# A change to a kernel

A Trainium2 kernel in Tile for eight cores. Each change is traced through the code before it is run; then its result is given, and at the end why.

## The inputs

From the reference program:

~~~python
kernel_name = 'mk_adaln_ffn_d1_seqx_r2_032373'
_drawn_inputs = setup_float32
def setup_float32(seed: int=0):
    np.random.seed(seed)
    _w = jnp.asarray
    def _rec_inputs():
        import jax
        import jax.numpy as jnp
        _rk = jax.random.key(0)
        x = -0.000125 + 0.9999 * jax.random.normal(jax.random.fold_in(_rk, 1), (2, 2048, 512), jnp.float32)
        _lenS = 2048 - jax.random.randint(jax.random.fold_in(_rk, 7), (2,), 0, max(1, 2048 // 4) + 1, jnp.int32)
        _lenS2 = 2048 - jax.random.randint(jax.random.fold_in(_rk, 8), (2,), 0, max(1, 2048 // 4) + 1, jnp.int32)
        cond_1024 = jax.random.uniform(jax.random.fold_in(_rk, 11), (2, 512), jnp.float32, 0.0, 0.999927)
        return (x, cond_1024)
    x, cond_1024 = _rec_inputs()
    def _L0_cond_setup():
        import jax, jax.numpy as jnp
        import numpy as np
        DT = 0.001
        key = jax.random.key(0)
        k1, k2 = jax.random.split(key)
        inputs = jax.random.normal(k1, (16, 1024, 512), dtype=jnp.float32)
        initial_state = jax.random.uniform(k2, (16, 512), dtype=jnp.float32)
        return {'inputs': inputs, 'initial_state': initial_state}
    _L0_cond_all = _L0_cond_setup()
    _L0_cond_in = {k: v for k, v in _L0_cond_all.items() if k in ()}
    del _L0_cond_all
    def _L0_ffn_setup():
        import jax, jax.numpy as jnp
        import numpy as np
        B, S, D = (4, 1024, 512)
        N_EXPERTS, EXPERT_SIZE = (16, 128)
        WIDTH = N_EXPERTS * EXPERT_SIZE
        key = jax.random.key(0)
        k_x, k_w1, k_w2, k_g = jax.random.split(key, 4)
        x = jax.random.normal(k_x, (B, S, D), dtype=jnp.float32)
        w1 = jax.random.normal(k_w1, (D, WIDTH), dtype=jnp.float32) / np.sqrt(D).astype(np.float32)
        b1 = jnp.zeros((WIDTH,), dtype=jnp.float32)
        w2 = jax.random.normal(k_w2, (WIDTH, D), dtype=jnp.float32) / np.sqrt(WIDTH).astype(np.float32)
        b2 = jnp.zeros((D,), dtype=jnp.float32)
        return {'x': x, 'w1': w1, 'b1': b1, 'w2': w2, 'b2': b2}
    _L0_ffn_all = _L0_ffn_setup()
    _L0_ffn_in = {k: v for k, v in _L0_ffn_all.items() if k in ('w1', 'b1', 'w2', 'b2')}
    del _L0_ffn_all
    return {'x': x, 'cond_1024': cond_1024, 'L0_ffn_w1': _L0_ffn_in['w1'], 'L0_ffn_b1': _L0_ffn_in['b1'], 'L0_ffn_w2': _L0_ffn_in['w2'], 'L0_ffn_b2': _L0_ffn_in['b2']}
def setup_float32(seed=0):
    import zlib
    import numpy as np
    out = dict(_drawn_inputs(seed))
    spreads = {'L0_ffn_b1': (0.0, 0.8), 'L0_ffn_b2': (0.0, 0.8)}
    factors = {}
    for name, (base, spread) in spreads.items():
        noise = np.random.default_rng([zlib.crc32(name.encode()), seed]).standard_normal(out[name].shape)
        drawn = base * np.exp(spread * noise) if base else spread * noise
        out[name] = jnp.asarray(drawn.astype(out[name].dtype))
    for name, factor in factors.items():
        out[name] = (out[name] * factor).astype(out[name].dtype)
    return out
def setup_inputs():
    return {k: jnp.asarray(v).astype(jnp.bfloat16) for k, v in setup_float32(0).items()}
~~~

## The kernel

This version passes the check below.

~~~python
import numpy as np
from concourse import mybir, bass
from concourse.libnrt import PhysicalAddress
from concourse.replica_groups import get_dma_mask_from_physical
from concourse.libnrt import logical_to_physical_core_id
F32 = mybir.dt.float32
BF = mybir.dt.bfloat16
I32 = mybir.dt.int32
A = mybir.AluOpType
ACTF = mybir.ActivationFunctionType
POOL = mybir.EngineType.Pool
SP = mybir.EngineType.SP
ACT = mybir.EngineType.Activation
P = 128
NT = 4
NC = 4
NJ = 16
TOK = 512
SB = 256
BLK = 16
DT2 = float(np.float32(0.001)) * 2
STAGES = [(0, 0, 512), (1, 0, 512), (2, 0, 512), (3, 0, 256), (3, 256, 256)]
def input_shard_spec():
    return {
        "x": ("core_a", None, None),
        "cond_1024": ("core_a", None),
    }
def kernel(tc, ins, outs):
    nc = tc.nc
    x, cond = ins["x"], ins["cond_1024"]
    w1, b1, w2, b2 = (ins["L0_ffn_" + k] for k in ("w1", "b1", "w2", "b2"))
    out = outs[0]
    v, g, s, pe = nc.vector, nc.gpsimd, nc.scalar, nc.tensor
    with tc.sbuf_pool(name="sb", bufs=1) as sb, tc.psum_pool(name="ps", bufs=8) as psp:
        def pst(shape=(P, 512), dt=F32):
            return psp.tile(list(shape), dt, name="ps", tag="ps")
        NS = len(STAGES)
        own, near, far = (0, 1, 0, 1), (0, 1, 1, 4), (1, 2, 0, 4)
        every_rank = tuple(range(1, 8))
        groups = [(0, 2 * (3 * 16 + 4 * 8), every_rank, (0, 1), (near, far)), (1, 3 * 16 + 4 * 8, every_rank, (2,), (near, far)),
                  (2, 3 * 16, (1, 2, 3), (3,), (near,)), (3, 4 * 8, (4, 5, 6, 7), (3,), (far,)),
                  (4, 2 * 16, (1, 2), (4,), ((0, 1, 0, 3),)), (5, 3 * 8, (4, 5, 6), (4,), ((1, 2, 0, 3),)),
                  (6, 16, (3,), (4,), ((0, 1, 3, 4),)), (7, 8, (7,), (4,), ((1, 2, 3, 4),))]
        NG = len(groups)
        land = [sb.tile([P, 8, n], BF, name=f"land{i}") for i, (t, o, n) in enumerate(STAGES)]
        every = sb.tile([P, NC, 2, 8], F32, name="every")
        with tc.collective(replica_groups=[list(range(8))], shared_outs=[every[:]] + [l[:, 1:, :] for l in land],
                           sems=NC + 1 + NG) as cc, tc.manual_schedule():
            sync_dep = mybir.DependencyInfo(mybir.DependencyClass.Sync, mybir.DependencyReason.DATA)
            flight = []
            def load(o, i, depth=6, after=None):
                d = nc.sync.dma_start(out=o, in_=i)
                if after is not None:
                    tc.add_manual_dep(d.ins, after.ins.name, sync_dep, reason="keep the DMA queues free for the exchanges")
                if len(flight) >= depth:
                    tc.add_manual_dep(d.ins, flight[-depth].ins.name, sync_dep, reason="short DMA queues for the exchange")
                flight.append(d)
            xh = [[sb.tile([P, 2, 2 * P], BF, name=f"x{k}_{h}") for h in range(2)] for k in range(2)]
            ct = sb.tile([NC, P], BF, name="ct")
            bt = sb.tile([NJ, P], BF, name="bt")
            for arm in tc.SwitchCoreId([SP]):
                kb = arm.logical % 4
                for h in range(2):
                    if h == 1:
                        nc.sync.dma_start(out=ct[:], in_=cond[0].rearrange("(j p) -> j p", p=P))
                    for k in range(2):
                        tok = h * TOK * 2 + kb * SB
                        for lo, hi in ((0, 1), (1, 2)) if h + k == 0 else ((0, 2),):
                            nc.sync.dma_start(out=xh[k][h][:, lo:hi, :], in_=x[0, tok + lo * P:tok + hi * P, 2 * k * P:2 * (k + 1) * P]
                                              .rearrange("(t p) d -> p t d", p=P))
            w1t = [sb.tile([P, 2048], BF, name=f"w1_{c}") for c in range(NC)]
            w2t = [sb.tile([P, 4, 512], BF, name=f"w2_{q}") for q in range(4)]
            b2t = sb.tile([P, 512], BF, name="b2t")
            def loadw1(c, q, after=None):
                load(w1t[c][:, q * 512:(q + 1) * 512], w1[c * P:(c + 1) * P, q * 512:(q + 1) * 512], after=after)
            for q in range(2):
                loadw1(0, q)
            dm = sb.tile([P, 512], BF, name="dm")
            v.memset(dm[:], 0.0)
            one = sb.tile([P, 1], F32, name="one")
            s.activation(one[:], dm[:, 0:1], ACTF.Relu)
            identf = sb.tile([P, P], F32, name="identf")
            ident = sb.tile([P, P], BF, name="ident")
            g.memset(identf[:], 0.0)
            g.affine_select(out=identf[:], in_=identf[:], compare_op=A.not_equal, fill=1.0, base=0,
                            pattern=[[-1, P]], channel_multiplier=1)
            g.tensor_copy(ident[:], identf[:])
            g.dma_start(out=bt[:], in_=b1.rearrange("(j p) -> j p", p=P))
            nhalf = sb.tile([P, 1], F32, name="nhalf")
            s.activation(nhalf[:], dm[:, 0:1], ACTF.Copy, bias=-0.5)
            nquart = sb.tile([P, 1], F32, name="nquart")
            s.activation(nquart[:], dm[:, 0:1], ACTF.Copy, bias=-0.25)
            rmask = sb.tile([P, 512], F32, name="rmask")
            v.memset(rmask[:], 1.0)
            v.memset(rmask[:].rearrange("p (a b) -> p a b", b=BLK)[:, :, 0:1], 0.0)
            bsx = sb.tile([P, NC, 2, SB // BLK + 1], F32, name="bsx")
            v.memset(bsx[:, :, :, 0], 0.0)
            pfx = sb.tile([P, 1 + NC * 8], F32, name="pfx")
            v.memset(pfx[:, 0:1], 0.0)
            pid = v.partition_id()
            prior = sb.tile([P, 8, 8], F32, name="prior")
            g.memset(prior[:], 0.0)
            prior2 = sb.tile([P, 8, 16], F32, name="prior2")
            g.memset(prior2[:], 0.0)
            for r in range(8):
                b4 = r // 4 * 4
                if r > b4:
                    g.memset(prior[:, r, b4:r], 1.0)
                    g.memset(prior2[:, r, 8 + b4:8 + r], 1.0)
                g.memset(prior2[:, r, b4:b4 + 4], 1.0)
            wm = pst()
            def warmup(n, w=512):
                for _ in range(n):
                    pe.matmul(wm[:, :w], dm[:, :P], dm[:, :w], start=True, stop=True)
            loc = sb.tile([P, NC, TOK], F32, name="loc")
            lv = loc[:].rearrange("p c (b k) -> p c b k", k=BLK)
            b1T = sb.tile([P, NJ], F32, name="b1T")
            init2 = sb.tile([P, NC], F32, name="init2")
            def scan(c, t0, t1):
                sl = loc[:, c, int(t0 * P):int(t1 * P)]
                return v.tensor_tensor_scan(sl, rmask[:, :int((t1 - t0) * P)], sl, 0.0, A.mult, A.add)
            def sendtot(c):
                return v.tensor_tensor_scan(bsx[:, c, 0, 1:], rmask[:, :16], lv[:, c, 0:16, BLK - 1], 0.0, A.mult, A.add)
            def trig(c):
                return cc.remote_dma_broadcast_einops(every[:, c, 0].unsqueeze(2), bsx[:, c, 0, 16:17], remote_sem=cc.sems[c],
                                                      repeat="R p u -> S p R u")
            def rate(c, t0, ps):
                return s.activation(loc[:, c, t0 * P:t0 * P + ps.shape[1]], ps, ACTF.Relu, scale=DT2)
            def tpose(ps, c, t):
                pe.transpose(ps, xh[c // 2][t // 2][:, t % 2, c % 2 * P:c % 2 * P + P], ident[:])
            warmup(4)
            for t in range(2):
                q = pst((P, P), BF)
                tpose(q[:], 0, t)
                rate(0, t, q[:])
                if t == 0:
                    warmup(1, 256)
            for cs in ((1,), (2, 3)):
                q = pst((P, len(cs) * 2 * P), BF)
                for i, c in enumerate(cs):
                    for t in range(2):
                        tpose(q[:, (2 * i + t) * P:(2 * i + t + 1) * P], c, t)
                for i, c in enumerate(cs):
                    rate(c, 0, q[:, 2 * i * P:2 * (i + 1) * P])
                if cs == (1,):
                    warmup(1, 256)
            bps = pst((P, 32), BF)
            pe.transpose(bps[:, 16:20], ct[:], ident[:NC, :NC])
            ini = s.activation(init2[:], bps[:, 16:20], ACTF.Copy, scale=2.0)
            warmup(1, 256)
            for k in range(2):
                q = pst((P, 4 * P), BF)
                for i in range(4):
                    tpose(q[:, i * P:i * P + P], 2 * k + i // 2, 2 + i % 2)
                for i in range(2 - k):
                    rate(2 * k + i, 2, q[:, 2 * i * P:2 * (i + 1) * P])
            pe.transpose(bps[:, 0:16], bt[:], ident[:NJ, :NJ])
            gate = scan(0, 0, 1)
            loadw1(0, 2, after=gate)
            loadw1(0, 3)
            scan(0, 1, 2)
            sendtot(0)
            trig(0)
            gate = scan(1, 0, 2)
            for k in range(4, 11):
                loadw1(k // 4, k % 4, after=gate if k == 4 else None)
            ex = sb.tile([P, NC, 2, SB // BLK], F32, name="ex")
            pre = sb.tile([P, NC, 2, SB + 1], F32, name="pre")
            kk = sb.tile([P, NC, 2, SB + 1], I32, name="kk")
            fl = sb.tile([P, NC, 2, SB + 1], I32, name="fl")
            spk = sb.tile([P, NC, TOK], BF, name="spk")
            def offs(c):
                cc.wait_inc(cc.sems[c], 16, acquire=[every[:, c, 0]])
                return v.tensor_tensor_scan(pfx[:, 1 + 8 * c:9 + 8 * c], every[:, c, 0],
                                            prior[:, bass.ds(pid, 1)].rearrange("p o i -> p (o i)"), 0.0, A.add, A.mult)
            def e0(c):
                return pfx[:, 8 * c:8 * c + 8][:, bass.ds(pid, 1)]
            def base(c):
                v.tensor_tensor(ex[:, c, 0], bsx[:, c, 0, 0:16], e0(c).to_broadcast([P, 16]), A.add)
            def col0(c):
                v.tensor_copy(pre[:, c, 0, 0:1], e0(c))
            def blocks(c):
                base(c), col0(c)
            mk = sb.tile([P, NC, 16], F32, name="mk")
            pfx2 = sb.tile([P, NC, 16], F32, name="pfx2")
            def offs2():
                cc.wait_inc(cc.sems[NC], 16, acquire=[every[:, :, 1]])
                v.tensor_tensor(mk[:], every[:].rearrange("p c u r -> p c (u r)"),
                                prior2[:, bass.ds(pid, 1)].to_broadcast([P, NC, 16]), A.mult)
                v.tensor_tensor_scan(pfx2[:].rearrange("p c i -> p (c i)"), rmask[:, :64], mk[:].rearrange("p c i -> p (c i)"),
                                     0.0, A.mult, A.add)
                e1 = pfx2[:, :, 15:16]
                v.tensor_tensor(ex[:, :, 1], bsx[:, :, 1, 0:16], e1.to_broadcast([P, NC, 16]), A.add)
                v.tensor_copy(pre[:, :, 1, 0:1], e1)
            def run(c, d, t, e=v):
                u, o = t // 2, t % 2 * P
                return e.tensor_tensor(pre[:, c:d, u, 1 + o:1 + o + P].rearrange("p c (b k) -> p c b k", k=BLK),
                                lv[:, c:d, t * 8:t * 8 + 8, :],
                                ex[:, c:d, u, t % 2 * 8:t % 2 * 8 + 8].unsqueeze(3).to_broadcast([P, d - c, 8, BLK]), A.add)
            def cols(t):
                return slice(P + 1, SB + 1) if t % 2 else slice(0, P + 1)
            def C(c, t):
                v.tensor_scalar(kk[:, c, t // 2, cols(t)], pre[:, c, t // 2, cols(t)], init2[:, c:c + 1], 0.5, A.add, A.subtract)
            def flo(c, d, t):
                v.tensor_scalar(fl[:, c:d, t // 2, cols(t)], kk[:, c:d, t // 2, cols(t)], 0.5, 0.25, A.mult, A.subtract)
            def spd(c, d, t):
                u, o = t // 2, t % 2 * P
                return v.tensor_tensor(spk[:, c:d, t * P:t * P + P], fl[:, c:d, u, o + 1:o + P + 1], fl[:, c:d, u, o:o + P], A.subtract)
            def R(c, t, e=v):
                return run(c, c + 1, t, e)
            def F(c, t):
                flo(c, c + 1, t)
            def S(c, t):
                return spd(c, c + 1, t)
            cc2 = sb.tile([P, P], F32, name="cc2")
            def K1(c, t):
                s.activation(cc2[:], pre[:, c, t // 2, cols(t)], ACTF.Identity, bias=init2[:, c:c + 1])
            def K2(c, t):
                s.activation(kk[:, c, t // 2, cols(t)], cc2[:], ACTF.Identity, bias=nhalf[:])
            def K(c, t):
                sl = cols(t)
                K1(c, t), K2(c, t)
                s.activation(fl[:, c, t // 2, sl], kk[:, c, t // 2, sl], ACTF.Identity, bias=nquart[:], scale=0.5)
            sc = scan(2, 0, 0.25)
            tc.add_manual_dep(sc.ins, ini.ins.name, sync_dep, reason="one wait less at the first count")
            offs(0)
            sendtot(1)
            trig(1)
            blocks(0)
            R(0, 0)
            R(0, 1, g)
            K1(0, 1)
            rate(3, 2, q[:, 2 * P:])
            K2(0, 1)
            s.activation(b1T[:], bps[:, 0:16], ACTF.Copy)
            C(0, 0)
            offs(1)
            F(0, 0)
            base(1)
            S(0, 0)
            col0(1)
            R(1, 0, g)
            R(1, 1, g)
            K(1, 1)
            scan(2, 0.25, 1)
            F(0, 1)
            C(1, 0)
            S(0, 1)
            gate = scan(2, 1, 2)
            for k in range(11, 15):
                loadw1(k // 4, k % 4, after=gate if k == 11 else None)
            F(1, 0)
            sendtot(2)
            trig(2)
            S(1, 0)
            scan(3, 0, 1.25)
            S(1, 1)
            offs(2)
            blocks(2)
            R(2, 1, g)
            K(2, 1)
            gate = R(2, 0)
            loadw1(3, 3, after=gate)
            for q in range(4):
                for j, m in ((0, 2), (2, 2)) if q < 3 else ((0, 2), (2, 1), (3, 1)):
                    load(w2t[q][:, j:j + m, :], w2[(q * 4 + j) * P:(q * 4 + j + m) * P, :].rearrange("(j p) d -> p j d", p=P))
            load(b2t[:], b2[None, :].to_broadcast([P, 512]))
            scan(3, 1.25, 2)
            C(2, 0)
            sendtot(3)
            trig(3)
            F(2, 0)
            S(2, 0)
            offs(3)
            S(2, 1)
            blocks(3)
            R(3, 1, g)
            K(3, 1)
            R(3, 0)
            C(3, 0)
            F(3, 0)
            S(3, 0)
            S(3, 1)
            for c in range(NC):
                scan(c, 2, 4)
                v.tensor_tensor_scan(bsx[:, c, 1, 1:], rmask[:, :16], lv[:, c, 16:, BLK - 1], 0.0, A.mult, A.add)
            cc.remote_dma_broadcast_einops(every[:, :, 1].rearrange("p c r -> p r c"), bsx[:, :, 1, 16], remote_sem=cc.sems[NC],
                                           repeat="R p c -> S p R c")
            offs2()
            for t in (2, 3):
                run(0, NC, t)
                for c in range(NC):
                    C(c, t)
                flo(0, NC, t)
                spd(0, NC, t)
            xb = []
            for t in range(NT):
                q = sb.tile([P, 512], F32, name=f"xb{t}")
                for k in range(2):
                    g.tensor_tensor(q[:, 2 * k * P:2 * (k + 1) * P], xh[k][t // 2][:, t % 2, :], b2t[:, 2 * k * P:2 * (k + 1) * P], A.add)
                xb.append(q)
            ht = [sb.tile([P, TOK], BF, name=f"h{j}") for j in range(NJ)]
            def hid(j, ps, lo, hi):
                s.activation(ht[j][:, lo:hi], ps, ACTF.Relu, bias=b1T[:, j:j + 1], scale=1000.0)
            def mm1(lo, hi):
                for j in range(NJ):
                    ps = pst((P, hi - lo))
                    for c in range(NC):
                        pe.matmul(ps[:], w1t[c][:, j * P:(j + 1) * P], spk[:, c, lo:hi], start=(c == 0), stop=(c == NC - 1))
                    hid(j, ps[:], lo, hi)
            warmup(6)
            ha = [[pst((P, 4, P)) for q in range(4)] for t in range(2)]
            for c in range(NC):
                for t in range(2):
                    for j in range(NJ):
                        pe.matmul(ha[t][j // 4][:, j % 4, :], w1t[c][:, j * P:(j + 1) * P], spk[:, c, t * P:(t + 1) * P],
                                  start=(c == 0 and j % 4 == 0), stop=(c == NC - 1 and j % 4 == 3))
            for t in range(2):
                for j in range(NJ):
                    hid(j, ha[t][j // 4][:, j % 4, :], t * P, (t + 1) * P)
            of = out.rearrange("b (u k v p) d -> p b k u v d", u=2, k=4, v=2)
            for i, (t, o, n) in enumerate(STAGES):
                if i in (2, 3):
                    mm1(i * P, i * P + P)
                for lo, hi in [(0, n)] if i < NS - 2 else [(0, 192), (192, n)]:
                    ps = pst()
                    for j in range(NJ):
                        pe.matmul(ps[:, :hi - lo], ht[j][:, t * P:(t + 1) * P], w2t[j // 4][:, j % 4, o + lo:o + hi],
                                  start=(j == 0), stop=(j == NJ - 1))
                    v.tensor_tensor(land[i][:, 0, lo:hi], ps[:, :hi - lo], xb[t][:, o + lo:o + hi], A.add)
            for arm in tc.SwitchCoreId([POOL, SP, ACT]):
                base = arm.logical - arm.logical % 8
                rank = arm.logical % 8
                if rank:
                    dst = logical_to_physical_core_id(base % 128, arm.node_id_4)
                    mask = get_dma_mask_from_physical(arm.pa.phys, dst)
                    d = PhysicalAddress.from_phys(dst, node_id=arm.node_id_4)
                def put(i, grid):
                    t, o, n = STAGES[i]
                    b0, b1, k0, k1 = grid
                    e = s if (i, grid) == (4, (0, 1, 3, 4)) else nc.sync
                    e.dma_start(out=of[:, b0:b1, k0:k1, t // 2, t % 2, o:o + n],
                                      in_=land[i][:].rearrange("p (b k) n -> p b k n", b=2)[:, b0:b1, k0:k1, :])
                for sem, inc, ranks, stages, grids in groups:
                    sem = cc.sems[NC + 1 + sem]
                    if rank == 0:
                        if near in grids:
                            for i in stages:
                                put(i, own)
                        cc.wait_inc(sem, inc, acquire=[land[i][:, r, :] for i in stages for r in ranks],
                                    expected_ns=6000 if ranks == (3,) else None)
                        for i in stages:
                            for grid in grids:
                                put(i, grid)
                    elif rank in ranks:
                        for i in stages:
                            cc.remote_dma(land[i][:, rank, :], land[i][:, 0, :], remote_sem=sem,
                                          pid=d.pnc, routing_id=d.rid, dma_engine_mask=mask)
~~~

## The check

Each version is built for the chip and then run in the instruction-level simulator with its race detector on. The run must end, and the outputs must be finite and agree with the reference within bounds. A version can fail by a data race, a semaphore race, a deadlock, NaN or inf, wrong values, a read of memory that it has not written, or a refusal by the build. The simulator fills memory that was never written with NaN and refuses most reads of bytes that still belong to an earlier tile. Tile gives a tile its slot at its first write; tiles of one tag take their slots in the order in which the code first writes them, while other ready work may be reordered; a deadlock over slots is found when the kernel is built.

## Change 1, to the kernel above

~~~diff
--- before.py
+++ after.py
@@ -162,7 +162,7 @@
             sendtot(0)
             trig(0)
             gate = scan(1, 0, 2)
-            for k in range(4, 11):
+            for k in range(4, 10):
                 loadw1(k // 4, k % 4, after=gate if k == 4 else None)
             ex = sb.tile([P, NC, 2, SB // BLK], F32, name="ex")
             pre = sb.tile([P, NC, 2, SB + 1], F32, name="pre")
@@ -203,15 +203,15 @@
                 v.tensor_scalar(kk[:, c, t // 2, cols(t)], pre[:, c, t // 2, cols(t)], init2[:, c:c + 1], 0.5, A.add, A.subtract)
             def flo(c, d, t):
                 v.tensor_scalar(fl[:, c:d, t // 2, cols(t)], kk[:, c:d, t // 2, cols(t)], 0.5, 0.25, A.mult, A.subtract)
-            def spd(c, d, t):
+            def spd(c, d, t, e=v):
                 u, o = t // 2, t % 2 * P
-                return v.tensor_tensor(spk[:, c:d, t * P:t * P + P], fl[:, c:d, u, o + 1:o + P + 1], fl[:, c:d, u, o:o + P], A.subtract)
+                return e.tensor_tensor(spk[:, c:d, t * P:t * P + P], fl[:, c:d, u, o + 1:o + P + 1], fl[:, c:d, u, o:o + P], A.subtract)
             def R(c, t, e=v):
                 return run(c, c + 1, t, e)
             def F(c, t):
                 flo(c, c + 1, t)
-            def S(c, t):
-                return spd(c, c + 1, t)
+            def S(c, t, e=v):
+                return spd(c, c + 1, t, e)
             cc2 = sb.tile([P, P], F32, name="cc2")
             def K1(c, t):
                 s.activation(cc2[:], pre[:, c, t // 2, cols(t)], ACTF.Identity, bias=init2[:, c:c + 1])
@@ -223,15 +223,16 @@
                 s.activation(fl[:, c, t // 2, sl], kk[:, c, t // 2, sl], ACTF.Identity, bias=nquart[:], scale=0.5)
             sc = scan(2, 0, 0.25)
             tc.add_manual_dep(sc.ins, ini.ins.name, sync_dep, reason="one wait less at the first count")
-            offs(0)
             sendtot(1)
             trig(1)
+            offs(0)
+            scan(2, 0.25, 0.5)
             blocks(0)
             R(0, 0)
             R(0, 1, g)
             K1(0, 1)
+            K2(0, 1)
             rate(3, 2, q[:, 2 * P:])
-            K2(0, 1)
             s.activation(b1T[:], bps[:, 0:16], ACTF.Copy)
             C(0, 0)
             offs(1)
@@ -240,23 +241,25 @@
             S(0, 0)
             col0(1)
             R(1, 0, g)
+            scan(2, 0.5, 0.75)
+            F(0, 1)
+            S(0, 1, g)
             R(1, 1, g)
             K(1, 1)
-            scan(2, 0.25, 1)
-            F(0, 1)
             C(1, 0)
-            S(0, 1)
-            gate = scan(2, 1, 2)
-            for k in range(11, 15):
-                loadw1(k // 4, k % 4, after=gate if k == 11 else None)
+            gate = scan(2, 0.75, 2)
+            for k in range(10, 15):
+                loadw1(k // 4, k % 4, after=gate if k == 10 else None)
             F(1, 0)
             sendtot(2)
             trig(2)
             S(1, 0)
-            scan(3, 0, 1.25)
-            S(1, 1)
+            scan(3, 0, 2)
             offs(2)
+            sendtot(3)
+            trig(3)
             blocks(2)
+            S(1, 1, g)
             R(2, 1, g)
             K(2, 1)
             gate = R(2, 0)
@@ -265,10 +268,7 @@
                 for j, m in ((0, 2), (2, 2)) if q < 3 else ((0, 2), (2, 1), (3, 1)):
                     load(w2t[q][:, j:j + m, :], w2[(q * 4 + j) * P:(q * 4 + j + m) * P, :].rearrange("(j p) d -> p j d", p=P))
             load(b2t[:], b2[None, :].to_broadcast([P, 512]))
-            scan(3, 1.25, 2)
             C(2, 0)
-            sendtot(3)
-            trig(3)
             F(2, 0)
             S(2, 0)
             offs(3)
~~~

### Trace

1. Hunks, in order.
   - Load range `4..10` becomes `4..9`: touches w1t[2] columns 1024:1536 (k=10), the SP queue and the `flight` list.
   - `spd` and `S` gain an engine argument: spk and fl.
   - `offs(0)` moves behind `sendtot(1)`, `trig(1)`, and `scan(2, 0.25, 0.5)` is added: every, pfx, bsx, loc[2], cc.sems[0] and cc.sems[1].
   - `K2(0,1)` moves ahead of `rate(3, 2, ...)`: cc2, kk, loc[3], PSUM tile q.
   - `scan(2, 0.5, 0.75)` is added; `F(0,1)` moves up; `S(0,1,g)` now runs on Pool.
   - The gate becomes `scan(2, 0.75, 2)`, and loads run k=10..14.
   - `scan(3, 0, 2)` replaces two scans; `sendtot(3)`, `trig(3)` move behind `offs(2)`; `S(1,1,g)` runs on Pool behind `blocks(2)`.
   - The old `scan(3, 1.25, 2)`, `sendtot(3)`, `trig(3)` lines go.

2. Weight loads. The calls give k=0,1, then 2,3, then 4..9, then 10..14, then `loadw1(3, 3)`, which is k=15. That is 16 quarters, each once. k=10 is `loadw1(2, 2)`, carrying `after=gate` because of `if k == 10`. Does the depth rule close a cycle? Each load after the first six depends on `flight[-6]`, an earlier load. The gate is a Vector scan whose predecessors include waits on cc.sems[0] and cc.sems[1], but no load. No w1t byte is read before the first-layer matmuls, so no cycle arises from here.

3. Scan coverage. `scan` slices `int(t0 * P):int(t1 * P)`. For c=2: 0:32, 32:64, 64:96, 96:256. The pieces tile 0:256 with no overlap, which matters because the scan is in place and a second pass would corrupt sums. Every start is a multiple of BLK=16, and `rmask[:, :n]` has zeros at 0, 16, 32, ..., so each block restarts correctly; the last piece uses 160 columns. For c=3, 0:256 once, rmask width 256. Columns 256:512 are still scanned by the final `scan(c, 2, 4)`.

4. Readers of those scans. `sendtot(2)` reads lv[:, 2, 0:16, 15], columns 15 to 255, behind `scan(2, 0.75, 2)` in the code. `sendtot(3)` follows `scan(3, 0, 2)`. `R(2,0)`, `R(2,1,g)`, `R(3,...)` all come later. loc[3] columns 0:256 come from `rate(3, 0, ...)`, written far above; `rate(3, 2, ...)` writes 256:512 only. No scan reads an unwritten column.

5. Exchange order. Could a core now wait for something no peer sends? Every core runs `trig(0)`, `sendtot(1)`, `trig(1)`, then `offs(0)` with `cc.wait_inc(cc.sems[0], 16, ...)`. `trig(1)` needs only `scan(1, 0, 2)` and `sendtot(1)`, both local and earlier. `trig(2)` follows `offs(1)`, whose peers' `trig(1)` wait for no later thing. `trig(3)` follows `offs(2)` in the code, as before. Each wait c is fed by a trigger preceding it in the same order on all ranks, so the chain is acyclic.

6. `trig(0)` and `trig(1)` may now be in flight together, where formerly the `offs(0)` wait stood between. The Trainium skill's DMA page warns that two transfers sharing one semaphore can satisfy a wait early. Here the call passes `remote_sem=cc.sems[c]`, so the receivers count on different semaphores. Destinations are every[:, 0, 0] and every[:, 1, 0], sources bsx[:, 0, 0, 16:17] and bsx[:, 1, 0, 16:17]. All disjoint; bsx[:, c, 0, 16] is not written again.

7. Could moving `trig(3)` earlier on its queue hold up a needed instruction? If it issues from Pool, the Pool order becomes R(0,1), R(1,0), S(0,1), R(1,1), trig(2), trig(3), S(1,1), R(2,1). `trig(3)` waits for `sendtot(3)`, behind `offs(2)`. `offs(2)` needs peers' `trig(2)`, already ahead on every Pool queue. Vector's `F(1,0)`, `S(1,0)` and `scan(3, 0, 2)` use R(1,0) and ACT's `rate(3, 0, ...)`, both upstream. If it issues from SP, it stands behind loads whose gates, `scan(1, 0, 2)` and `scan(2, 0.75, 2)`, are upstream. Either placement drains.

8. `S(0,1,g)`: with t=1, u=0, o=128, it reads fl[:, 0, 0, 129:257] and 128:256. Column 128 comes from `F(0, 0)` (cols 0:129), columns 129:257 from `F(0, 1)`, now placed directly before it. `F(0,1)` reads kk 129:257 from `K2(0, 1)`, which reads cc2 from `K1(0, 1)`. All precede in the code, so Tile sees these cross-engine reads and places the semaphores.

9. `S(1,1,g)`: column 128 from `F(1, 0)` on Vector, columns 129:257 from `K(1, 1)` on ACT. `F(1, 0)` stands above `sendtot(2)`, hence before. Its output is spk[:, 1, 128:256], disjoint from `S(1,0)`'s 0:128. `K(1,1)` rewrites cc2 only after `K2(0,1)` on the same engine, in program order and tracked by tile.

10. Is Pool legal for it? All operands are SBUF tiles; PSUM is not touched. Inputs are int32, output bf16. The GPSIMD page says integer-native add needs all three dtypes equal to one 32-bit integer type, with the ordinary path in fp32. These counts are well below 2^24: under about 256·8·2 tokens of small rates times 0.002, so the fp32 difference is exact and small, and bf16 holds it. Whether a builder check bars int32 to bf16 subtraction on Pool is not stated; the printed lines show nothing against it.

11. Pool read-after-write across cores: S reads partitions 0..127 lane by lane, produced by Vector and ACT, so no Q7 core reads another's output. Reads of spk by PE in the `ha` loop come after both in the code, with cross-engine tracking.

12. `rate(3, 2, q[:, 2 * P:])` after `K2(0,1)`: is q still the transpose tile? `loadw1` has its own parameter q, and the `for q in range(4)` w2 loop stands later. So q is the k=1 PSUM tile. The eight ps slots (wm, two, two, bps, two) are released by their ACT reads before `ha` needs them; `b1T` and `rate` still precede it.

13. Remaining moves. `blocks(0)` follows `offs(0)`; `base(1)`, `col0(1)` follow `offs(1)`; `C(1,0)` follows `R(1,0,g)`; `offs(3)` still follows `trig(3)`; `sc` keeps its dependency on `ini`. No new tile is allocated.

14. Weighing: no fault was found. The riskiest new access is `S(1,1,g)`, reading fl from two engines; `F(1, 0)` and `K(1, 1)` both precede it and close it. The forecast is that the version passes, with the Pool dtype mix as the residual doubt.

Verdict before the run: it passes the check (chance of passing: 87 in 100).

### Result

The version was refused by the build.

~~~text
AssertionError: tensor_tensor on nc.gpsimd: subtract with in0 dt.int32, in1 dt.int32 and out dt.bfloat16 has no Pool-engine datapath: with a floating-point out the Pool engine runs only pow, or add, subtract and mult on floating-point inputs (neuron-cc: NCC_IBIR766 "the Pool engine only supports pow/add/subtract/mult for float TensorTensor", or NCC_IXCG966 / NCC_IXCG083 when in0 is a 32- or 64-bit integer); use nc.vector.tensor_tensor
~~~

## Trying a fix

The build refuses a Pool `tensor_tensor` subtract with in0 and in1 int32 and out bfloat16: with a floating-point output, Pool subtracts only floating-point inputs. `spd` subtracts two slices of `fl`, an I32 tile, into `spk`, a BF tile. The change passes `g` through the new engine argument in `S(0, 1, g)` and again in `S(1, 1, g)`; both calls have this dtype mix. The other Pool `tensor_tensor` calls, in `run` and for `xb`, have floating-point inputs. A repair can supply an engine that takes this mix, or floating-point inputs. `fl` has to stay I32, since its conversion yields the floor of the halved count, and a float copy would add a tile and instructions. Vector already runs this subtraction in `S(0, 0)`, so only the two engine arguments are dropped, and their new places stay.

~~~diff
--- before.py
+++ after.py
@@ -244,5 +244,5 @@
             scan(2, 0.5, 0.75)
             F(0, 1)
-            S(0, 1, g)
+            S(0, 1)
             R(1, 1, g)
             K(1, 1)
@@ -260,5 +260,5 @@
             trig(3)
             blocks(2)
-            S(1, 1, g)
+            S(1, 1)
             R(2, 1, g)
             K(2, 1)
~~~

Both calls fall back to `e=v`, the form the passing kernel used, so no int32 to bfloat16 subtraction remains on Pool. On Vector, `S(0, 1)` waits for `K2(0, 1)` through `F(0, 1)`, and `S(1, 1)` waits for `K(1, 1)`; both need only earlier work, so no wait cycle arises. The refusal came before any simulation, so it says nothing of the moved exchanges: `trig(1)` before `offs(0)` and `trig(3)` moved up to right behind `offs(2)`. Their separate semaphores and buffers make a pass likely. Chance of passing: 92 in 100.

The patched version passed the check.

The pass confirms that the refusal came from the two Pool calls, and the patch cures the fault for the check; it was not run on a chip. It gives up one part of the change, the two subtractions on Pool, and leaves the engine arguments of `S` and `spd` unused. The moved scans, loads and triggers passed together here, so this pass proves none of them alone. The printed code shows no other Pool call with this mix.

## Why change 1 failed

The rule that decides is the one the build states: for a floating-point output, Pool's `tensor_tensor` subtract needs floating-point inputs. The operands' declared dtypes settle it, whatever values they hold. Before the change `spd` called `v.tensor_tensor` outright, so no call of `S` could reach Pool, and Vector takes integer inputs with this output.

On a chip. The build refuses this version, so no program exists and nothing reaches a chip.

The trace in hindsight. Step 10 is where the forecast failed. It listed the types correctly, "Inputs are int32, output bf16", noticed that the GPSIMD page's integer case needs all dtypes equal to one 32-bit type, and then assumed that any other mix takes an ordinary fp32 path. It closed with "the printed lines show nothing against it". How an add is computed does not settle whether a subtract with these dtypes can be built. The declarations of `fl` and `spk`, set beside the float-only operands of `R(c, t, g)`, showed a type mix that no earlier Pool `tensor_tensor` in the kernel used; that was a reason for more doubt, though the refusal itself first shows in the message.

Step 12 says that all eight `ps` slots are released by ACT reads. That is not so for `wm`, which no engine reads: its last access is the matmuls of `warmup(6)`, which stand before `ha`, so the step's conclusion holds.

Step 14 named `S(1,1,g)` the riskiest access, but weighed its ordering and left the type mix as residual doubt. The patched version keeps the moved places of both calls and passes, which agrees with the ordering found in steps 8 and 9.

To carry over. When a `tensor_tensor` moves from Vector to Pool, look up the declared dtypes of both inputs and the output: by the build's message, with a floating-point output Pool runs only pow, or add, subtract and mult on floating-point inputs, so int32 inputs with a bf16 output have no Pool path for subtract, even though Vector accepts them.
